# A change to a kernel

A Trainium2 kernel in raw Bass. Each change is traced through the code before it is run; then its result is given, and at the end why.

## The inputs

From the reference program:

~~~python
kernel_name = 'mk_xattn_seq_d2_seqx_r4_8b08bb'
~~~

The reference program's inputs, by name, type and shape:

~~~text
x: float32 [8, 112, 512]
ctx_2048: float32 [8, 375, 512]
mask_BxS2_bf1: bool [8, 375]
L0_xattn_ln1_w: float32 [512]
L0_xattn_ln1_b: float32 [512]
L0_xattn_q_w: float32 [512, 512]
L0_xattn_q_b: float32 [512]
L0_xattn_k_w: float32 [512, 512]
L0_xattn_k_b: float32 [512]
L0_xattn_v_w: float32 [512, 512]
L0_xattn_v_b: float32 [512]
L0_xattn_cproj_w: float32 [512, 512]
L0_xattn_cproj_b: float32 [512]
L0_xattn_ln2_w: float32 [512]
L0_xattn_ln2_b: float32 [512]
L0_xattn_fc_w: float32 [512, 2048]
L0_xattn_fc_b: float32 [2048]
L0_xattn_proj_w: float32 [2048, 512]
L0_xattn_proj_b: float32 [512]
L1_xattn_ln1_scale: float32 [512]
L1_xattn_ln1_offset: float32 [512]
L1_xattn_wq1: float32 [512, 2048]
L1_xattn_bq1: float32 [2048]
L1_xattn_wk1: float32 [512, 2048]
L1_xattn_bk1: float32 [2048]
L1_xattn_wv1: float32 [512, 2048]
L1_xattn_bv1: float32 [2048]
L1_xattn_wo1: float32 [2048, 512]
L1_xattn_bo1: float32 [512]
L1_xattn_bias_k1: float32 [1, 1, 16, 128]
L1_xattn_bias_v1: float32 [1, 1, 16, 128]
L1_xattn_ln2_scale: float32 [512]
L1_xattn_ln2_offset: float32 [512]
L1_xattn_wq2: float32 [512, 2048]
L1_xattn_bq2: float32 [2048]
L1_xattn_wk2: float32 [512, 2048]
L1_xattn_bk2: float32 [2048]
L1_xattn_wv2: float32 [512, 2048]
L1_xattn_bv2: float32 [2048]
L1_xattn_wo2: float32 [2048, 512]
L1_xattn_bo2: float32 [512]
L1_xattn_bias_k2: float32 [1, 1, 16, 128]
L1_xattn_bias_v2: float32 [1, 1, 16, 128]
L1_xattn_ln_mlp_scale: float32 [512]
L1_xattn_ln_mlp_offset: float32 [512]
L1_xattn_w_fc1: float32 [512, 2048]
L1_xattn_b_fc1: float32 [2048]
L1_xattn_w_fc2: float32 [2048, 512]
L1_xattn_b_fc2: float32 [512]
~~~

## The kernel

This version passes the check below. Parts that the changes do not touch are left out, as marked.

~~~python
from contextlib import ExitStack
import concourse.bass as bass
from concourse import mybir
F32 = mybir.dt.float32
F32R = mybir.dt.float32r
U8 = mybir.dt.uint8
ACT = mybir.ActivationFunctionType
ALU = mybir.AluOpType
AX_X = mybir.AxisListType.X
ds = bass.ds
P = 128
NB = 8
# ... lines 13 to 15 left out
D = 512
DT = D // P
# ... lines 18 to 24 left out
NT = 4
# ... lines 26 to 45 left out
BANDS = 4
# ... lines 47 to 86 left out
        self.batch = att.batch0 + blocks * NB + self.b
# ... lines 88 to 98 left out
        self.block_b = B_V0 if att.layer == 0 else B_L1 + 2 + PER_LAYER * a + group
# ... lines 100 to 130 left out
ATT0 = Attention(0, SUB0, 0, 0, 0)
ATT1 = Attention(1, 1, NB * NT, NB * NT * SUB0, NB)
def wait(eng, sem, value):
    if isinstance(value, int) and value <= 0:
        return
    eng.wait_ge(sem, value)
def build(nc, x_in, ctx_in, kd_in_all, mask_in, blocks_a, blocks_b, vec_a, vec_b, value_rows, value_bias_rows, row_bias, eye, out):
    q_scr = nc.dram_tensor("q_scratch", [GROUPS, NT, P, NB * P], F32).ap()
    o_scr = nc.dram_tensor("o_scratch", [GROUPS, NB, P, NT * LQ], F32).ap()
    ctx_scr = nc.dram_tensor("context", [NB, P, DT * KW], F32).ap()
    kd_scr = nc.dram_tensor("context_by_key_halves", [NB, DT, P, 2 * 3 * P], F32).ap()
    turned_scr = nc.dram_tensor("turned_probabilities", [2, P, BLOCKS * P], F32).ap()
    pex_scr = nc.dram_tensor("extra_probability", [2 * GROUPS, NB, NT * P], F32).ap()
    with ExitStack() as ctx:
        def sb(name, shape, dt=F32):
            return ctx.enter_context(nc.sbuf_tensor(name, shape, dt))
        def sem(name):
            return ctx.enter_context(nc.semaphore(name))
# ... lines 149 to 174 left out
        w_raw = [sb(f"w_raw_{s}", [P, DT, D]) for s in "ab"]
# ... lines 176 to 206 left out
        ps_y = [ps_k, ps_v, *ps_o]
        ps_c = [ps_v, ps_o[1]]
        ps_s0, ps_t0, ps_o0 = [*ps_s, ps_t[1], ps_o[1]], ps_t[0], ps_o[0]
        vecs_in, mask_in_sem = sem("vecs_in"), sem("mask_in")
        x_in_sem = [sem(f"x_in{i}") for i in range(2)]
        ctx_in_sem = [sem(f"ctx_in{i}") for i in range(2)]
        vec_t, vec_ev, vec_split, xv_diff = (sem(n) for n in ("vec_t", "vec_ev", "vec_split", "xv_diff"))
        cleared, warm = sem("cleared"), sem("warm")
        w_in = [sem(f"w_in_{s}") for s in "ab"]
        w_hi = [sem(f"w_hi_{s}") for s in "ab"]
        w_lo = [sem(f"w_lo_{s}") for s in "ab"]
        ln_stat, ln_agg, ln_std, ln_rstd, ln_xhat, ln_turn, ln_act, ln_hi, ln_lo = (
            sem("ln_" + n) for n in ("stat", "agg", "std", "rstd", "xhat", "turn", "act", "hi", "lo"))
        bias_in, bias_add = sem("bias_in"), sem("bias_add")
        q_mm, q_act, q_hi, q_lo = (sem("q_" + n) for n in ("mm", "act", "hi", "lo"))
        q_out = [sem(f"q_out{i}") for i in range(4)]
        q_in = [sem(f"q_in{i}") for i in range(2)]
        cs_hi, cs_lo = sem("cs_hi"), sem("cs_lo")
        k_mm, k_hi, k_lo, k_extra = sem("k_mm"), sem("k_hi"), sem("k_lo"), sem("k_extra")
        v_mm, v_ev = sem("v_mm"), sem("v_ev")
        ctx_out = sem("ctx_out")
        kd_in, kd_out, ct_in, turned_in, extra_out = (
            [sem(f"{n}{i}") for i in range(2)] for n in ("kd_in", "kd_out", "ct_in", "turned_in", "extra_out"))
        ck_in = [sem(f"ck_in{d}") for d in range(DT)]
        block_turn, blocks_out, t_hi = sem("block_turn"), sem("blocks_out"), sem("t_hi")
        last_turn, last_hi, last_lo = sem("last_turn"), sem("last_hi"), sem("last_lo")
        kd_hi, kd_lo = sem("kd_hi"), sem("kd_lo")
        t_lo, c_mm, c_hi, c_lo = sem("t_lo"), sem("c_mm"), sem("c_hi"), sem("c_lo")
        early_hi, early_lo = sem("early_hi"), sem("early_lo")
        extra_ev, extra_in, z_term, z_mm, z_ev = (
            sem(n) for n in ("extra_ev", "extra_in", "z_term", "z_mm", "z_ev"))
        z_out = [sem(f"z_out{i}") for i in range(2)]
        s_mm, s_max, s_exp, s_rcp, s_norm = (sem("s_" + n) for n in ("mm", "max", "exp", "rcp", "norm"))
        key_masked = sem("key_masked")
        t_mm, t_ev, av_mm = sem("t_mm"), sem("t_ev"), sem("av_mm")
        o_ev, o_lo = sem("o_ev"), sem("o_lo")
        p_in = [sem(f"p_in{i}") for i in range(len(OUT_CHUNKS))]
        p_hi, p_lo = sem("p_hi"), sem("p_lo")
        y_mm, x_add = sem("y_mm"), sem("x_add")
        h_mm, h_act, h_hi, h_lo = (sem("h_" + n) for n in ("mm", "act", "hi", "lo"))
        stored = sem("stored")
        act_waited, dve_waited, pool_waited, sp_waited = (sem(n + "_waited") for n in ("act", "dve", "pool", "sp"))
        block = ctx.enter_context(nc.Block())
        def schedule(eng, ln, contexts, query, attend_first, attend, project, mlp):
            ln(0, 0)
            contexts(ATT0, 0)
# ... lines 253 to 260 left out
            for a in range(0, 2):
                ln(2 + a, 5 * RT + 4 * RT * a)
                contexts(ATT1, a)
                for half in range(GROUPS // 2):
                    for slot, first in ((0, A_L1), (1, B_L1)):
# ... lines 266 to 268 left out
                        query(1, a, group, slot, PER_LAYER * a + half + first, 1 + 4 * a + group,
# ... lines 270 to 281 left out
        def pair_of(att, a, group, p, one_batch, final=False):
            for parity in range(2):
                one_batch(Place(att, a, group, p, parity, final))
        def batches_first(eng, prologue, one_batch):
            prologue(Place(ATT0, 0, 0, 0, 0))
            pair_of(ATT0, 0, 0, 0, one_batch)
            for p in range(1, PAIRS - 1):
                pair_of(ATT0, 0, 0, p, one_batch)
# ... lines 290 to 380 left out
        def has_pending(e):
            return not (isinstance(e, int) and e == 0)
        def pending(e):
            if isinstance(e, int) and e == 1:
# ... lines 385 to 420 left out
        def later_rows(norm):
            if norm is None:
                return {}
            if isinstance(norm, int) and norm == 0:
                return {0: (4,), 1: (5, 6)}
            return {0: (5,), 1: (6,)}
        def exists(slot, n):
            return not isinstance(n, int) or n < (N_A, N_B)[slot]
        def cols(att):
            return col_b if att.layer else col_a
        @block.sync
        def _(sp):
            def load_block(slot, n, columns=range(NT)):
                if not exists(slot, n):
# ... lines 435 to 441 stand in the diff
                wait(sp, bias_add, RT * e)
                sp.dma_start(bias_row[:], row_bias[ds(e, 1), :].partition_broadcast(P)).then_inc(bias_in, 16)
                sp.sem_inc(sp_waited, 1)
                if isinstance(e, int) and e == 1:
                    load_block(0, A_M0 + 1, [3])
                if isinstance(e, int) and e in (1, 4):
# ... lines 448 to 451 left out
            def load_context(place):
                wait(sp, cs_lo, DT * (place.batch - 1))
# ... lines 454 to 461 left out
            def load_by_key(place, d):
                wait(sp, c_mm, NT * (place.visit - 1) + d + 1)
                sp.sem_inc(sp_waited, 1)
                sp.dma_start(ckd[:, d, :].bitcast(F32), kd_scr[place.b, d]).then_inc(ck_in[d], 16)
            def contexts(att, a):
# ... lines 467 to 474 left out
                for parity in range(2):
                    load_whole(Place(att, a, 0, 0, parity))
                for d in range(DT):
                    load_by_key(Place(att, a, 0, 0, 0), d)
            def query(layer, a, group, slot, n, step, norm=None, between=None, pieces=range(2 * NT)):
                for i in pieces:
# ... lines 481 to 487 left out
                    if not layer and i == 4:
                        for j in range(4):
                            sp.wait_ge(q_out[j], 16)
                        load_q(Place(ATT0, 0, 0, 0, 0))
# ... lines 492 to 495 left out
            def load_q(place):
                wait(sp, s_mm, place.att.units_before(place.tile - NT))
                n = P if place.att.layer else LQ
                src = q_scr[place.group, :, :, place.b * n:(place.b + 1) * n].rearrange("t p r -> p t r")
                dst = q_by_layer[place.att.layer][place.parity][1].bitcast(F32).rearrange("p (t r) -> p t r", t=NT)
                sp.dma_start(dst, src).then_inc(q_in[place.parity], 16)
# ... lines 502 to 517 left out
            def land(group, a, part=range(len(OUT_CHUNKS))):
                for i in range(2):
                    sp.wait_ge(z_out[i], 16 * 2 * QUADS * (GROUPS * a + group + 1))
                for c in part:
# ... lines 522 to 524 left out
                    src = o_scr[group, b0:b0 + nb].rearrange("b p f -> p b f")
                    sp.sem_inc(sp_waited, 1)
                    sp.dma_start(landing(c).rearrange("p (b f) -> p b f", b=nb), src).then_inc(p_in[c], 16)
            def attend(a):
# ... lines 529 to 539 left out
                def load_extra(place):
                    first = place.quarter - 2
                    for i in range(2):
                        sp.wait_ge(extra_out[i], 16 * (place.pairs + first))
                    wait(sp, z_term, NT * place.quads)
                    sp.sem_inc(sp_waited, 1)
                    src = pex_scr[ds(place.block, 1), ds(place.b - 2 + first, 2)].rearrange("o b f -> o (b f)")
                    sp.dma_start(extra[:, 2 * first * NT * P:(2 * first + 2) * NT * P],
                                 src.partition_broadcast(P)).then_inc(extra_in, 16)
# ... lines 549 to 552 left out
                def load_turned(place):
                    sp.wait_ge(blocks_out, 16 * turned_batches(place) + 16)
                    wait(sp, c_mm, NT * (place.visit - 1))
                    sp.sem_inc(sp_waited, 1)
                    src = turned_scr[place.parity].rearrange("(i a) (s f) -> s a i f", i=BANDS, s=4)
                    for s in range(4):
                        rows = slice(SQUARE * s, SQUARE * (s + 1))
                        dst = pt[place.parity][1][rows, :].bitcast(F32).rearrange("a (i f) -> a i f", i=BANDS)
                        sp.dma_start(dst, src[s]).then_inc(turned_in[place.parity], 16)
# ... lines 562 to 576 left out
                def one_batch(place):
                    for t in range(NT):
# ... lines 579 to 602 left out
                        if place.fetches is not None:
                            load_block(place.fetches, (place.block_a, place.block_b)[place.fetches] + 1, [t])
# ... lines 605 to 614 left out
            def load_by_key_raw(fg):
                for parity in range(2):
                    src = kd_in_all[ds(2 * fg + parity, 1)].rearrange("o p f -> (o p) f")
                    sp.dma_start(ctx_raw[parity][:], src).then_inc(kd_in[parity], 16)
# ... lines 619 to 629 left out
            def mlp(m, fg, e, x0, norm=None, before=None):
                na, nb = mlp_block(m, fg)
                if m == 0:
                    for parity in range(2):
                        sp.wait_ge(kd_lo, 6 * fg + 3 * parity + 3)
                        sp.sem_inc(sp_waited, 1)
                        for s in range(2):
                            dst = kd_scr[2 * fg + parity, :, :, 3 * P * s:3 * P * (s + 1)].rearrange("d p f -> p d f")
                            src = pt[parity][s][:].bitcast(F32).rearrange("p (d f) -> p d f", d=DT)
                            sp.dma_start(dst, src).then_inc(kd_out[parity], 16)
                    if not (isinstance(fg, int) and fg == 3):
# ... lines 641 to 644 left out
                if isinstance(fg, int) and m == 1 and fg == 3:
                    for r in range(RT):
                        sp.wait_ge(x_add, x0 + r + 1)
                        sp.dma_start(out[r * P:(r + 1) * P, :], x[:, r, :]).then_inc(stored, 16)
                    sp.wait_ge(stored, 16 * RT)
            def load_x(i):
                r0, r1 = X_PARTS[i]
                src = x_in[r0 * P:r1 * P, :].rearrange("(r p) d -> p r d", p=P)
                sp.dma_start(x[:, r0:r1, :], src).then_inc(x_in_sem[i], 16)
            def load_first_block(slot):
                src = (blocks_a, blocks_b)[slot][0].rearrange("p (k n) -> p k n", k=DT)
                for c in range(DT):
                    sp.dma_start(w_raw[slot][:, c, :], src[:, c, :]).then_inc(w_in[slot], 16)
            load_context(Place(ATT0, 0, 0, 0, 0))
            load_first_block(1)
            sp.dma_start(ident[:], eye).then_inc(vecs_in, 16)
            sp.dma_start(prob[0][0:N_CA, 0:P], vec_a).then_inc(vecs_in, 16)
            sp.dma_start(prob[0][:, P:2 * P], vec_b).then_inc(vecs_in, 16)
            sp.dma_start(prob[0][0:32, 2 * P:3 * P], value_rows).then_inc(vecs_in, 16)
            sp.dma_start(prob[0][0:32, 3 * P:4 * P], value_bias_rows).then_inc(vecs_in, 16)
            load_x(0)
            load_first_block(0)
            load_x(1)
            load_context(Place(ATT0, 0, 0, 0, 1))
# ... lines 669 to 671 left out
        def _(pool):
            def split_lo(slot, n, subs=range(NT)):
                if not exists(slot, n):
                    return
                for s in subs:
                    pool.wait_ge(w_hi[slot], 4 * n + s + 1)
                    part = slice(s * P, (s + 1) * P)
                    pool.tensor_tensor(w[slot][1][:, :, part], w_raw[slot][:, :, part], w[slot][0][:, :, part],
# ... lines 680 to 685 stand in the diff
                        add_bias(r)
                    pool.wait_ge(ln_xhat, RT)
                    for r in range(4, RT):
                        add_bias(r)
                    context_lo(Place(ATT0, 0, 0, 0, 1))
                    return
                pool.wait_ge(ln_lo, RT * e + RT)
                split_lo(*pending(e)[0:2])
# ... lines 694 to 698 left out
            def context_lo(place):
                pool.wait_ge(cs_hi, place.batch + 1)
                for c in range(DT):
                    part = slice(c * KW, (c + 1) * KW)
                    pool.tensor_tensor(cs[place.parity][1][:, part], ctx_raw[place.parity][:, part],
                                       cs[place.parity][0][:, part], ALU.subtract).then_inc(cs_lo, 1)
            def whole_lo(place):
                pool.wait_ge(cs_hi, place.batch + 1)
                hi, lo = cs[place.parity]
                for c in range(DT):
                    part = slice(c * KW, (c + 1) * KW)
                    pool.tensor_tensor(lo[:, part], lo[:, part].bitcast(F32), hi[:, part], ALU.subtract).then_inc(cs_lo, 1)
# ... lines 711 to 716 left out
            def attend(a):
                def extra_key(place, t):
                    col = 16 * place.a + NT * place.group + t
                    wait(pool, s_mm, ATT1.units_before(place.tile + t - 1))
# ... lines 721 to 723 left out
                def turned_lo(place):
                    pool.wait_ge(t_hi, turned_batches(place) + 1)
                    for j in range(3):
                        hi, lo = (key_tile(s, place, j) for s in range(2))
                        pool.tensor_tensor(lo, lo.bitcast(F32), hi, ALU.subtract).then_inc(t_lo, 1)
# ... lines 729 to 733 left out
                def one_batch(place):
                    for t in range(NT):
# ... lines 736 to 742 left out
                        if place.split_column(t) is not None:
                            split_lo(0, place.block_a + 1, [place.split_column(t)])
                        split_lo(1, place.block_b, place.split_own(t))
                def epilogue(place):
                    split_lo(1, place.block_b + 1)
                batches(pool, a, prologue, one_batch, epilogue)
            def project(layer, a, group, slot, n, step, x0, norm=None):
                if layer and group + 1 < GROUPS:
                    split_lo(slot, n + 1)
            def mlp(m, fg, e, x0, norm=None, before=None):
                na, nb = mlp_block(m, fg)
                for part in range(6 if m == 0 else 0):
# ... lines 755 to 758 left out
                    pool.tensor_tensor(lo, raw, hi, ALU.subtract).then_inc(kd_lo, 1)
                split_lo(0, na + 1)
                if norm is None:
                    split_lo(1, nb + 1)
            pool.wait_ge(vec_split, 2)
            schedule(pool, ln, skip, skip, attend_first, attend, project, mlp)
        @block.scalar
        def _(act):
            def split_hi(slot, n, subs, free):
                if not exists(slot, n) or not subs:
                    return
                act.wait_ge(w_in[slot], 16 * NT * (n + 1))
                for s in subs:
                    if free:
                        act.wait_ge(*free(s))
                    act.activation(w[slot][0][:, :, s * P:(s + 1) * P], w_raw[slot][:, :, s * P:(s + 1) * P],
                                   ACT.Identity).then_inc(w_hi[slot], 1)
            def deviation(e, r):
                act.wait_ge(ln_agg, RT * e + r + 1)
                if isinstance(e, int) and (e, r) == (0, 0):
                    act.wait_ge(warm, 1)
                act.sem_inc(act_waited, 1)
                act.activation(std[:, r:r + 1], mean_var[:, r, 1:2], ACT.Sqrt, bias=eps_column[:, 0:1]).then_inc(ln_std, 1)
            def scaled(e, r):
                act.wait_ge(ln_turn, RT * e + r + 1)
                wait(act, ln_lo, RT * e + r - 1)
                act.sem_inc(act_waited, 1)
                for c in range(DT):
                    last = act.activation(o[r % 2][:, c * P:(c + 1) * P], ps_t[r % 2][:, c * P:(c + 1) * P], ACT.Identity,
                                          bias=col_a[:, ds(C_LN + 8 * e + 4 + c, 1)],
                                          scale=col_a[:, ds(C_LN + 8 * e + c, 1)])
                last.then_inc(ln_act, 1)
            def split_pending(e, subs):
                slot, n, products = pending(e)
# ... lines 793 to 812 stand in the diff
                    deviation(0, 6)
            def query(layer, a, group, slot, n, step, norm=None, between=None, pieces=range(2 * NT)):
                scale = float((HD1 if layer else HD0) ** -0.5)
                for i in pieces:
                    t, half = i % NT, i // NT
                    col = (N_CB1 * a + C_BQ1 if layer else C_BQ0) + NT * group + t
                    act.wait_ge(q_mm, 8 * step + i + 1)
# ... lines 820 to 822 left out
                    wait(act, q_out[place], 16 * (stores_before(place, layer, a, group) + (i // 2 if between else half)))
# ... lines 824 to 828 left out
                    act.activation(row, bank, ACT.Identity, scale=scale,
                                   bias=(col_b if layer else col_a)[:, ds(col, 1)]).then_inc(q_act, 1)
                    for row in later_rows(norm).get(i, ()):
                        scaled(norm, row)
                    if norm is not None and layer and i == 3:
                        split_pending(norm, range(4))
                    if half:
                        split_hi(slot, n + 1, [t], lambda s: (q_mm, 8 * step + NT + s + 1))
                    if between:
                        between(i)
                    if layer and group == GROUPS - 2 and i in (4, 6):
                        whole_hi(Place(ATT1, a, 0, 0, i // 2 - 2))
            def whole_hi(place):
                act.wait_ge(ct_in[place.parity], 16 * place.pairs + 16)
                hi, lo = (part[:, 0:DT * KW] for part in cs[place.parity])
                act.activation(hi, lo.bitcast(F32), ACT.Identity).then_inc(cs_hi, 1)
            def value_out(place, i):
                n = KEY_TILES[i][1]
                act.wait_ge(v_mm, 3 * place.batch + i + 1)
                wait(act, av_mm, place.tile - NT)
                act.activation(v[place.parity][0:n, i, :], ps_v[0:n, :], ACT.Identity).then_inc(v_ev, 1)
            def split_q(place):
                act.wait_ge(q_in[place.parity], 16 * place.same_parity + 16)
                halves = q_by_layer[place.att.layer][place.parity]
                act.activation(halves[0], halves[1].bitcast(F32), ACT.Identity).then_inc(q_hi, 1)
            def attend_first():
                def key_hi(place, t):
                    tile = place.tile + t
                    act.wait_ge(k_mm, tile + 1)
                    wait(act, s_mm, ATT0.units_before(tile - 1))
                    act.sem_inc(act_waited, 1)
                    act.activation(k[t % 2][0][:], key_bank(place, t)[:, 0:KW], ACT.Identity,
                                   bias=col_a[:, C_BK0 + t:C_BK0 + t + 1]).then_inc(k_hi, 1)
                def turned(place, t, j):
                    act.wait_ge(t_mm, place.unit + SUB0 * t + j + 1)
                    wait(act, av_mm, place.tile + t)
                    act.activation(prob_t[j][:], turn_bank(place, t, j)[:, 0:3 * LQ], ACT.Identity).then_inc(t_ev, 1)
# ... lines 866 to 870 left out
                def output_hi(place, t):
                    act.wait_ge(av_mm, place.tile + t + 1)
                    act.activation(act_t[0][:, t, ds(place.b * LQ, LQ)], ps_o0[:, 0:LQ], ACT.Identity,
                                   bias=col_a[:, C_BV0 + t:C_BV0 + t + 1]).then_inc(o_ev, 1)
                def prologue(place):
# ... lines 876 to 878 left out
                    for j in range(SUB0):
                        exp(place, 0, j)
                        if j == 0:
                            value_out(place.next(), 0)
# ... lines 883 to 967 left out
            def attend(a):
                def key_hi(place, t):
                    tile = place.tile + t
                    act.wait_ge(k_mm, tile + 1)
                    wait(act, s_mm, ATT1.units_before(tile - 1))
# ... lines 973 to 975 left out
                def turned_hi(place):
                    act.wait_ge(turned_in[place.parity], 64 * turned_of_parity(place) + 64)
                    act.activation(pt[place.parity][0][:], pt[place.parity][1][:].bitcast(F32),
                                   ACT.Identity).then_inc(t_hi, 1)
                def last_turned_hi(place, t):
# ... lines 981 to 983 left out
                    act.activation(last_place(0, place, t), last_turned(t), ACT.Identity).then_inc(last_hi, 1)
                def sum_hi(place, d):
# ... lines 986 to 988 left out
                    act.activation(sums[0][:, d, place.quarter * HALF:(place.quarter + 1) * HALF], ps_c[d % 2][:, 0:HALF],
                                   ACT.Identity).then_inc(c_hi, 1)
                def extra_term(place, t):
# ... lines 992 to 994 left out
                    wait(act, z_ev, NT * place.quads + t)
# ... lines 996 to 1057 left out
                def epilogue(place):
# ... lines 1059 to 1061 left out
                    act.activation(first_outputs_early(early[0]), landing(0).rearrange("p (b t r) -> p b t r", t=NT, r=LQ),
                                   ACT.Identity).then_inc(early_hi, 1)
# ... lines 1064 to 1070 left out
            def outputs_hi(a, group, *free):
                for c in range(len(OUT_CHUNKS)):
                    act.wait_ge(p_in[c], 16 * (GROUPS * a + group + 1))
                    act.wait_ge(*free[min(c, len(free) - 1)])
                    act.activation(chunk_place(0, group, c), landed_chunk(group, c), ACT.Identity).then_inc(p_hi, 1)
# ... lines 1076 to 1096 left out
            def mlp(m, fg, e, x0, norm=None, before=None):
                na, nb = mlp_block(m, fg)
                def by_key_hi(fg, part):
                    parity, cols = part // 3, slice(part % 3 * D, (part % 3 + 1) * D)
                    if part % 3 == 0:
                        act.wait_ge(kd_in[parity], 16 * fg + 16)
                        wait(act, kd_out[parity], 32 * fg)
                    raw = ctx_raw[parity][:, cols].rearrange("p (d n) -> p d n", d=DT)
                    act.activation(by_key_place(parity, part % 3, 0), raw, ACT.Identity).then_inc(kd_hi, 1)
                for c, (r0, nr) in enumerate(MLP_CHUNKS):
                    for f in range(4):
# ... lines 1108 to 1110 left out
                        wait(act, h_lo, u - 1)
# ... lines 1112 to 1142 left out
        def _(dve):
            def split_lo(slot, n, subs):
                if not exists(slot, n):
                    return
                for s in subs:
                    dve.wait_ge(w_hi[slot], 4 * n + s + 1)
                    part = slice(s * P, (s + 1) * P)
                    dve.tensor_tensor(w[slot][1][:, :, part], w_raw[slot][:, :, part], w[slot][0][:, :, part],
                                      ALU.subtract).then_inc(w_lo[slot], 1)
# ... lines 1152 to 1157 left out
            def measure(e, r):
                if isinstance(e, int) and e:
# ... lines 1160 to 1165 left out
            def normalized(e, r):
                dve.wait_ge(ln_rstd, RT * e + r + 1)
                wait(dve, ln_turn, RT * e + r - 1)
                if isinstance(e, int) and e == 1:
# ... lines 1170 to 1173 left out
                dve.tensor_scalar(row_place(e, r), x[:, r, :], mean_var[:, r, 0:1], rstd[:, r:r + 1],
                                  ALU.subtract, ALU.mult).then_inc(ln_xhat, 1)
            def halves(e, r):
# ... lines 1177 to 1180 left out
                dve.tensor_tensor(act_t[1][:, :, r * P:(r + 1) * P], z, act_t[0][:, :, r * P:(r + 1) * P],
                                  ALU.subtract).then_inc(ln_lo, 1)
            def columns():
                dve.wait_ge(vec_t, 1)
                dve.wait_ge(cleared, 2)
                dve.tensor_scalar(col_a[:, 0:NT], ps_t[0][:, 0:NT], float(HD0 ** -0.5), None, ALU.mult).then_inc(vec_ev, 1)
                dve.tensor_copy(col_a[:, NT:N_CA], ps_t[0][:, NT:N_CA]).then_inc(vec_ev, 1)
                by_layer = [t.rearrange("p (a c) -> p a c", a=2) for t in (col_b[:], ps_t[1][:, 0:P])]
                dve.tensor_scalar(by_layer[0][:, :, 0:16], by_layer[1][:, :, 0:16], float(HD1 ** -0.5), None,
                                  ALU.mult).then_inc(vec_ev, 1)
                dve.tensor_copy(by_layer[0][:, :, 16:N_CB1], by_layer[1][:, :, 16:N_CB1]).then_inc(vec_ev, 1)
                dve.wait_ge(vec_ev, 4)
# ... lines 1193 to 1195 left out
                dve.tensor_tensor(extra[1], by_layer[0][:, :, C_XK1:N_CB1], extra[0], ALU.subtract).then_inc(vec_split, 1)
                dve.wait_ge(vecs_in, 16 * 5)
                dve.tensor_tensor(key_add[0:32, 0:P], prob[0][0:32, 2 * P:3 * P], prob[0][0:32, 3 * P:4 * P],
                                  ALU.subtract).then_inc(xv_diff, 1)
            def ln(e, x0):
                if isinstance(e, int) and e == 0:
                    first = Place(ATT0, 0, 0, 0, 0)
                    def scale_rows(rows):
                        for r in rows:
                            reciprocal_deviation(0, r)
                            normalized(0, r)
                    def measure_rows(rows):
                        for r in rows:
                            statistics(0, r)
                        for r in rows:
# ... lines 1211 to 1217 stand in the diff
                    scale_rows((0, 1))
                    measure_rows((2, 3))
# ... lines 1220 to 1226 stand in the diff
                    dve.tensor_copy(extra_delta[:], ps_s[0][:, 0:32]).then_inc(vec_ev, 1)
                    dve.wait_ge(x_in_sem[1], 16)
                    measure_rows((4, 5))
                    scale_rows((4, 5))
                    measure_rows((6,))
                    scale_rows((6,))
# ... lines 1233 to 1235 left out
                elif not (isinstance(e, int) and e in (1, 4)):
                    halves(e, RT - 1)
            def query(layer, a, group, slot, n, step, norm=None, between=None, pieces=range(2 * NT)):
                for t in (i - NT for i in pieces if i >= NT):
                    if between:
                        between(t)
                    if layer or t < NT - 1:
                        split_lo(slot, n + 1, [t])
# ... lines 1244 to 1246 left out
            def first_context_lo(place):
                dve.wait_ge(cs_hi, place.batch + 1)
                for c in range(DT):
                    part = slice(c * KW, (c + 1) * KW)
                    dve.tensor_tensor(cs[place.parity][1][:, part], ctx_raw[place.parity][:, part],
                                      cs[place.parity][0][:, part], ALU.subtract).then_inc(cs_lo, 1)
            def contexts(att, a):
                if not att.layer:
                    context_hi(Place(att, a, 0, 0, 1))
            def split_q(place):
                dve.wait_ge(q_hi, place.batch + 1)
                hi, lo = q_by_layer[place.att.layer][place.parity]
                dve.tensor_tensor(lo, lo.bitcast(F32), hi, ALU.subtract).then_inc(q_lo, 1)
# ... lines 1260 to 1266 left out
            def attend_first():
                def key_lo(place, t):
                    dve.wait_ge(k_hi, place.tile + t + 1)
                    dve.scalar_tensor_tensor(out=k[t % 2][1][:], in0=key_bank(place, t)[:, 0:KW], scalar=col_a[:, C_BK0 + t:C_BK0 + t + 1],
                                             in1=k[t % 2][0][:], op0=ALU.add, op1=ALU.subtract).then_inc(k_lo, 1)
                def mask_keys(place):
                    dve.tensor_scalar(key_add[:], mask_u8[:, ds(place.b * LK, LK)], -1.0, LARGEST,
                                      ALU.add, ALU.mult).then_inc(key_masked, 1)
                    dve.wait_ge(key_masked, place.batch + 1)
                def masked_maximum(place, t, j):
# ... lines 1277 to 1280 left out
                    wait(dve, t_mm, unit - SUB0 + 1)
# ... lines 1282 to 1287 left out
                def output_lo(place, t):
                    rows = ds(place.b * LQ, LQ)
                    dve.wait_ge(o_ev, place.tile + t + 1)
                    dve.scalar_tensor_tensor(out=act_t[1][:, t, rows], in0=ps_o0[:, 0:LQ],
                                             scalar=col_a[:, C_BV0 + t:C_BV0 + t + 1], in1=act_t[0][:, t, rows],
                                             op0=ALU.add, op1=ALU.subtract).then_inc(o_lo, 1)
# ... lines 1294 to 1316 left out
                def one_batch(place):
                    for t in range(NT):
                        following = place.key(t + 1)
                        for j in range(SUB0):
# ... lines 1321 to 1334 left out
                            if (t, j) == (2, 0) and place.after(2):
                                wait(dve, k_mm, place.after(2).tile - NT)
# ... lines 1337 to 1353 left out
            def attend(a):
                def key_lo(place, t):
                    dve.wait_ge(k_hi, place.tile + t + 1)
                    dve.scalar_tensor_tensor(out=k[t % 2][1][:, 0:LK], in0=key_bank(place, t)[:, 0:LK],
                                             scalar=col_b[:, ds(place.column((C_BK0, C_BK1), t), 1)],
                                             in1=k[t % 2][0][:, 0:LK], op0=ALU.add, op1=ALU.subtract).then_inc(k_lo, 1)
# ... lines 1360 to 1363 left out
                def normalized_1(place, t):
# ... lines 1365 to 1374 left out
                    if t == 0:
                        wait(dve, blocks_out, 16 * (turned_batches(place) - (place.head and place.parity)))
                    dve.transpose(image(place).rearrange("p (s j t e) -> p t j s e", s=4, j=3, t=NT)[:, t],
                                  prob[buf][:, 0:BLOCKS * SQUARE].rearrange("p (j s e) -> p j s e", j=3, s=4)).then_inc(block_turn, 1)
                def last_turned_lo(place, t):
                    dve.wait_ge(last_hi, NT * a + t + 1)
                    dve.tensor_tensor(last_place(1, place, t), last_turned(t), last_place(0, place, t),
                                      ALU.subtract).then_inc(last_lo, 1)
                def sum_lo(place, d):
                    cols = slice(place.quarter * HALF, (place.quarter + 1) * HALF)
                    dve.wait_ge(c_hi, NT * place.visit + d + 1)
                    dve.tensor_tensor(sums[1][:, d, cols], ps_c[d % 2][:, 0:HALF], sums[0][:, d, cols],
                                      ALU.subtract).then_inc(c_lo, 1)
                def output(place, t):
                    dve.wait_ge(z_mm, NT * place.quads + t + 1)
                    dve.wait_ge(z_term, NT * place.quads + t + 1)
                    wait(dve, z_out[t % 2], 16 * (2 * place.quads + t // 2))
# ... lines 1392 to 1449 left out
            def outputs_lo(a, group, c):
                dve.wait_ge(p_hi, 3 * (GROUPS * a + group) + c + 1)
                dve.tensor_tensor(chunk_place(1, group, c), landed_chunk(group, c), chunk_place(0, group, c),
                                  ALU.subtract).then_inc(p_lo, 1)
            def add_y(r, e, x0, bank=None):
                dve.wait_ge(y_mm, x0 + r + 1)
                dve.wait_ge(bias_add, RT * e + r + 1)
                wait(dve, x_add, x0 + r + 1 - RT)
# ... lines 1458 to 1509 left out
            def mlp(m, fg, e, x0, norm=None, before=None):
                na, nb = mlp_block(m, fg)
                def hidden(c):
                    r0, nr = MLP_CHUNKS[c]
                    wait(dve, y_mm, x0)
                    for f in range(4):
# ... lines 1516 to 1520 left out
                        dve.tensor_tensor(lo, prob[f % 2][:, 0:nr], hi, ALU.subtract).then_inc(h_lo, 1)
# ... lines 1522 to 1560 left out
        def _(pe):
# ... lines 1562 to 1566 left out
            def turn_row(e, r):
                pe.wait_ge(ln_xhat, RT * e + r + 1)
                wait(pe, ln_act, RT * e + r - 1)
                if isinstance(e, int) and e == 0:
                    pe.wait_ge(vec_ev, 4)
# ... lines 1572 to 1574 left out
            def ln(e, x0):
                if isinstance(e, int) and e == 0:
                    first = Place(ATT0, 0, 0, 0, 0)
                    value(first, 0)
# ... lines 1579 to 1582 left out
                    value(first, 1)
                    turn_row(0, 2)
                    turn_row(0, 3)
                    value(first, 2)
# ... lines 1587 to 1593 left out
            def last_piece(place, t):
                if LAST_PIECE_PARTS[t][0] == 0:
                    pe.wait_ge(w_lo[1], 4 * (PER_LAYER * place.a + 1 + B_L1) + NT)
                    pe.wait_ge(q_act, 8 * 4 * (place.a + 1) + 5)
                query_products(1, 1, query_bank(7, skip), 3, 1, LAST_PIECE_PARTS[t])
            def query(layer, a, group, slot, n, step, norm=None, between=None, pieces=range(2 * NT)):
                for i in pieces:
# ... lines 1601 to 1603 left out
                    pe.wait_ge(w_lo[slot], 4 * n + t + 1)
                    wait(pe, q_act, 8 * step + i - (2 if between else 3))
# ... lines 1606 to 1612 left out
            def context_ready(place):
                pe.wait_ge(cs_hi, place.batch + 1)
                if not place.att.layer:
                    pe.wait_ge(cs_lo, DT * place.batch + DT)
            def key(place, t, part=(0, DT)):
                if part[0] == 0:
                    if t == 0:
                        context_ready(place)
                    pe.wait_ge(w_lo[0], 4 * place.block_a + t + 1)
                    if two_key_banks(place, t) and not place.att.layer:
                        pe.wait_ge(q_act, 7)
                    wait(pe, k_lo, place.tile + t - (1 if two_key_banks(place, t) else 0))
                for c in range(*part):
                    if t == 0 and place.att.layer:
                        pe.wait_ge(cs_lo, DT * place.batch + c + 1)
                    last = product(key_bank(place, t)[:, 0:KW],
                                   [w[0][s][:, c, t * P:(t + 1) * P] for s in range(2)],
                                   [cs[place.parity][s][:, c * KW:(c + 1) * KW] for s in range(2)],
                                   c == 0, c == DT - 1)
                if part[1] == DT:
                    last.then_inc(k_mm, 1)
            def value(place, i, start=0, end=DT):
# ... lines 1635 to 1644 stand in the diff
                if end == DT:
                    last.then_inc(v_mm, 1)
            def first_row(r, part=(0, NT)):
                if part[0] == 0:
                    pe.wait_ge(w_lo[1], 4 * B_O0 + 4)
                    pe.wait_ge(o_lo, NT * -(-(r + 1) * P // LQ))
# ... lines 1651 to 1663 left out
            def attend_first():
                def score_quad(place, t):
                    pe.wait_ge(k_lo, place.tile + t + 1)
                    if t == 0:
                        pe.wait_ge(q_lo, place.batch + 1)
                    wait(pe, s_max, place.unit + SUB0 * t)
# ... lines 1670 to 1676 left out
                def turn(place, t, j):
                    unit = place.unit + SUB0 * t + j
                    pe.wait_ge(s_norm, unit + 1)
                    if place.final and (t, j) == (0, 1):
                        pe.wait_ge(v_ev, 3 * place.batch + 3)
                    else:
                        wait(pe, t_ev, unit - 1 if place.final and t == 0 and j else unit)
# ... lines 1684 to 1687 left out
                def weighted(place, t):
                    if t == 0:
                        pe.wait_ge(v_ev, 3 * place.batch + 3)
                    wait(pe, o_lo, place.tile + t)
# ... lines 1692 to 1722 left out
            def attend(a):
                def scores(place, t):
# ... lines 1725 to 1727 left out
                    wait(pe, s_exp, unit - 1)
# ... lines 1729 to 1751 left out
                def head_output(place, t):
                    pe.wait_ge(w_lo[1], 4 * place.block_b + t + 1)
                    wait(pe, z_ev, NT * place.quads + max(t - 1, 0))
# ... lines 1755 to 1760 left out
                def prologue(place):
                    def between(i):
# ... lines 1763 to 1766 left out
                        if i == 4:
                            pe.wait_ge(q_lo, place.batch + 1)
# ... lines 1769 to 1772 left out
                def one_batch(place):
                    for t in range(NT):
                        for head in heads(place, t)[0:1]:
                            head_output(quad_before(place), head)
                        if t == 2 and not place.final:
                            pe.wait_ge(q_lo, place.batch + 2)
# ... lines 1779 to 1800 left out
            def bank_read(r, x0):
                before = r - 4 if r >= 4 else (r + 4 if r + 4 < RT else r) - RT
                wait(pe, x_add, x0 + before + 1)
# ... lines 1804 to 1809 left out
            def project(layer, a, group, slot, n, step, x0, norm=None):
# ... lines 1811 to 1819 left out
                pe.wait_ge(w_lo[slot], 4 * n + 4)
# ... lines 1821 to 1921 left out
~~~

## The check

Each version is built for the chip and then run in the instruction-level simulator with its race detector on. The run must end, and the outputs must be finite and agree with the reference within bounds. A version can fail by a data race, a semaphore race, a deadlock, NaN or inf, wrong values, a read of memory that it has not written, or a refusal by the build. The simulator fills memory that was never written with NaN and refuses most reads of bytes that still belong to an earlier tile.

## Change 1, to the kernel above

~~~diff
--- before.py
+++ after.py
@@ -435,7 +435,8 @@
                     return
                 src = (blocks_a, blocks_b)[slot][ds(n, 1)].rearrange("o p (k n) -> (o p) k n", k=DT)
                 for t in columns:
-                    wait(sp, w_lo[slot], 4 * (n - 1) + t + 1)
+                    first = isinstance(n, int) and (slot, n) == (1, 1)
+                    wait(sp, w_lo[slot], 4 if first else 4 * (n - 1) + t + 1)
                     part = slice(t * P, (t + 1) * P)
                     sp.dma_start(w_raw[slot][:, :, part], src[:, :, part]).then_inc(w_in[slot], 16)
             def ln(e, x0):
@@ -680,6 +681,7 @@
                                        ALU.subtract).then_inc(w_lo[slot], 1)
             def ln(e, x0):
                 if isinstance(e, int) and e == 0:
+                    split_lo(0, 0)
                     pool.wait_ge(bias_in, 16)
                     pool.wait_ge(ln_lo, 4)
                     for r in range(4):
@@ -793,20 +795,22 @@
                 split_hi(slot, n, subs, lambda s: (y_mm, products))
             def ln(e, x0):
                 if isinstance(e, int) and e == 0:
-                    split_hi(1, 0, range(4), None)
+                    for c in range(DT):
+                        act.wait_ge(w_in[1], 16 * (c + 1))
+                        act.activation(w[1][0][:, c, :], w_raw[1][:, c, :], ACT.Identity).then_inc(w_hi[1], 1)
+                    value_out(Place(ATT0, 0, 0, 0, 0), 0)
                     deviation(0, 0)
                     deviation(0, 1)
                     split_hi(0, 0, (0, 1), None)
+                    act.wait_ge(vec_ev, 4)
+                    scaled(0, 0)
                     deviation(0, 2)
                     deviation(0, 3)
-                    value_out(Place(ATT0, 0, 0, 0, 0), 0)
-                    act.wait_ge(vec_ev, 4)
-                    scaled(0, 0)
                     scaled(0, 1)
-                    split_hi(0, 0, (2, 3), None)
                     value_out(Place(ATT0, 0, 0, 0, 0), 1)
                     scaled(0, 2)
                     scaled(0, 3)
+                    split_hi(0, 0, (2, 3), None)
                     value_out(Place(ATT0, 0, 0, 0, 0), 2)
                     deviation(0, 4)
                     deviation(0, 5)
@@ -1211,7 +1215,10 @@
                             mean_variance(0, r)
                     context_hi(first)
                     first_context_lo(first)
-                    split_lo(1, 0, range(4))
+                    for c in range(DT):
+                        dve.wait_ge(w_hi[1], c + 1)
+                        dve.tensor_tensor(w[1][1][:, c, :], w_raw[1][:, c, :], w[1][0][:, c, :],
+                                          ALU.subtract).then_inc(w_lo[1], 1)
                     columns()
                     dve.wait_ge(x_in_sem[0], 16)
                     measure_rows((0, 1))
@@ -1220,7 +1227,6 @@
                     scale_rows((2, 3))
                     halves(0, 0)
                     halves(0, 1)
-                    split_lo(0, 0, range(4))
                     halves(0, 2)
                     halves(0, 3)
                     dve.wait_ge(vec_t, 2)
@@ -1635,10 +1641,13 @@
                 if start == 0:
                     if i == 0:
                         context_ready(place)
-                        pe.wait_ge(w_lo[1], 4 * place.block_b + 4)
+                        if place.batch:
+                            pe.wait_ge(w_lo[1], 4 * place.block_b + 4)
                     wait(pe, v_ev, 3 * place.batch + i)
                 k0, n = KEY_TILES[i]
                 for c in range(start, end):
+                    if place.batch == 0 and i == 0:
+                        pe.wait_ge(w_lo[1], c + 1)
                     last = product(ps_v[0:n, :],
                                    [cs[place.parity][s][:, c * KW + k0:c * KW + k0 + n] for s in range(2)],
                                    [w[1][s][:, c, :] for s in range(2)], c == 0, c == DT - 1)
~~~

### Trace

1. Hunks, in the diff's order.
   - SP `load_block`: for `(slot, n) == (1, 1)` every column waits `w_lo[1]` >= 4 instead of t+1. It touches `w_raw[1]`.
   - Pool `ln(0)`: gains `split_lo(0, 0)`, which writes `w[0][1]` and increments `w_lo[0]`.
   - ACT `ln(0)`: slot 1 block 0 is split by row chunk c, each chunk after `w_in[1]` >= 16*(c+1). `value_out(...,0)`, `scaled(0,0)` and the split of columns 2 and 3 of slot 0 move.
   - DVE, first place: `w[1][1]` is made by chunk, with `w_hi[1]` >= c+1 and one `w_lo[1]` increment each.
   - DVE, second place: `split_lo(0, 0, range(4))` is removed.
   - PE `value`: for batch 0, i = 0 the wait on `w_lo[1]` becomes c+1 inside the chunk loop.

2. SP `load_block(1, 1)`. The first block is now consumed by chunk, so a column of `w_raw[1]` crosses all four chunks. Could the load overwrite a chunk that DVE has not read? DVE increments `w_lo[1]` once per chunk, so 4 means that all four subtractions are done. Each followed ACT's read through `w_hi[1]` >= c+1. `4 if first` therefore covers both readers. For n = 2 the old formula gives 4+t+1, and block 1 is split by column again, so the totals agree: 4 increments per block.

3. Pool `split_lo(0, 0)`. It waits for `w_hi[0]` >= 1, 2, 3, 4, reads `w_raw[0]` and `w[0][0]`, and writes `w[0][1]`. All are SBUF, and this is the same instruction that Pool uses for later blocks.
   Two engines now increment `w_lo[0]`: Pool for block 0, and DVE for block 1. Can DVE's block 1 increments mix with Pool's? A block 1 split needs `w_hi[0]` >= 5. ACT gives that only after `w_in[0]` >= 128, and the four loads behind it wait for `w_lo[0]` >= 1, 2, 3, 4. Pool's four increments come first.

4. Can Pool's early wait stop the others? Pool needs `w_hi[0]` = 4, and ACT gives the last two after `scaled(0,3)`.
   - `scaled(0,3)` needs `ln_turn` >= 4 and `ln_lo` >= 2. `ln_lo` 2 comes from DVE `halves(0,1)`, which no longer has a slot 0 split ahead of `halves(0,2)`.
   - `ln_turn` 4 comes from PE `turn_row(0,3)`, which needs `ln_xhat` >= 4 and `ln_act` >= 2. DVE `normalized(0,3)` needs `ln_rstd` and `ln_turn` >= 2. ACT issues `deviation(0,3)` and `scaled(0,1)` earlier.
   - Pool waits `vec_split` 2 before its schedule, and DVE gives that in `columns()`.
   No printed DVE or PE wait before those points needs Pool's slot 0 work. No cycle appears here.

5. ACT's new order. `value_out(...,0)` now stands before `deviation(0,0)` and needs `v_mm` >= 1. PE's `value(first, 0)` needs `cs_hi`, `cs_lo` and `w_lo[1]` up to 4. DVE produces the context halves and then the four chunk results before `columns()`, needing from ACT only `w_hi[1]` 1 to 4, which ACT issued already.
   `scaled(0,0)` now stands before `deviation(0,2)`. It needs `ln_turn` 1, thus `ln_xhat` 1, thus `ln_std` 1 from `deviation(0,0)`, which is ahead of it. Row 2's deviation is not needed for that. `vec_ev` >= 4 comes from `columns()`. PE `value(first,1)` waits `v_ev` >= 1, and PE `turn_row(0,3)` wants `ln_act` 2, given before `value_out(...,1)`. This order also runs. PE lines 1579 to 1582 are left out and are not guessed at.

6. PE `value`, batch 0, i = 0. At c = 0 it waits `w_lo[1]` >= 1, at c = 3 >= 4. It reads `w[1][s][:, c, :]`, exactly the chunk that DVE's (c+1)th increment covers. All four increments come from DVE, a strict FIFO whose semaphore update fires on completion. The high half is covered through `w_hi[1]` >= c+1. i = 1 and 2 follow on the same queue. For batch 1 and later `4 * place.block_b + 4` is restored.

7. ACT's chunk waits. The producer is `load_first_block(1)`: four `sp.dma_start(w_raw[slot][:, c, :], src[:, c, :]).then_inc(w_in[slot], 16)` with nothing between them. All four can be in flight on the one semaphore `w_in[1]`.
   Does `w_in[1]` >= 16 show that chunk 0 landed? The old `split_hi(1, 0, ...)` waited `16 * NT` = 64, the sum of all four, so the order of completion did not matter. The new waits are 16, 32, 48 and 64.
   The Trainium skill, under DMA: Bandwidth & Descriptors, says that DMAs from one issuing engine do not complete in FIFO order, and that two in flight on one semaphore can fill each other's count. Its advice is one semaphore per in-flight slot.
   Trip c = 0: the value 16 can come from chunk 1's DMA, or from a mix of partial counts, while chunk 0 is still being written. ACT then reads `w_raw[1][:, 0, :]`. Trip c = 1: 32 can come from chunks 0 and 2. Trip c = 2: 48 can leave out chunk 2. Only c = 3 at 64 is unambiguous.

8. Does another line order these DMAs? `load_first_block` has no `sp.wait_ge` in its loop, and SP's issue order is not completion order. ACT's earlier waits add nothing about the chunks. The Place objects and `load_context` use `ctx_in_sem`, a different semaphore. Nothing closes the suspicion. Elsewhere the printed kernel gives each in-flight DMA its own semaphore (`ck_in[d]`, `p_in[c]`, `x_in_sem[i]`) or waits for the total (`vecs_in` 16*5, `turned_in` 64).

9. Weighing. Slot reuse, the Pool move, the ACT order and PE's chunk waits hold on the printed lines. The fault is the partial wait on `w_in[1]`, which any of several unordered increments can meet, almost at the start of the run. The unordered read of `w_raw[1]` against its DMA write follows from the same wait, so a data race report is the second possibility. In simulated time the chunks may well land in order, so wrong numbers are less likely than a detector report. The forecast is a semaphore race at ACT's first chunk waits.

Verdict before the run: it fails with a semaphore race (chance of passing: 10 in 100).

### Result

The version failed with a semaphore race.

~~~text
SemaphoreRace: Activation (I-5142) waits for semaphore $113 w_in_b >= 16, which can be met by SP (I-54) (incremented it to 16) and also by SP (I-57) (incremented it to 64): on hardware the wait may pass after either.
~~~

## Trying a fix

Step 7 found this. Activation I-5142 is the c = 0 wait, `w_in_b` >= 16; SP I-54 and I-57, likely the first and fourth chunk loads, raise that one semaphore to 16 and 64. Each chunk needs its own semaphore, and later `w_in[1]` totals must drop by 64.

~~~diff
--- before.py
+++ after.py
@@ -214,4 +214,5 @@
         cleared, warm = sem("cleared"), sem("warm")
         w_in = [sem(f"w_in_{s}") for s in "ab"]
+        w_first = [sem(f"w_first{c}") for c in range(DT)]
         w_hi = [sem(f"w_hi_{s}") for s in "ab"]
         w_lo = [sem(f"w_lo_{s}") for s in "ab"]
@@ -656,5 +657,5 @@
                 src = (blocks_a, blocks_b)[slot][0].rearrange("p (k n) -> p k n", k=DT)
                 for c in range(DT):
-                    sp.dma_start(w_raw[slot][:, c, :], src[:, c, :]).then_inc(w_in[slot], 16)
+                    sp.dma_start(w_raw[slot][:, c, :], src[:, c, :]).then_inc(w_first[c] if slot else w_in[slot], 16)
             load_context(Place(ATT0, 0, 0, 0, 0))
             load_first_block(1)
@@ -770,5 +771,5 @@
                 if not exists(slot, n) or not subs:
                     return
-                act.wait_ge(w_in[slot], 16 * NT * (n + 1))
+                act.wait_ge(w_in[slot], 16 * NT * (n + 1 - slot))
                 for s in subs:
                     if free:
@@ -797,5 +798,5 @@
                 if isinstance(e, int) and e == 0:
                     for c in range(DT):
-                        act.wait_ge(w_in[1], 16 * (c + 1))
+                        act.wait_ge(w_first[c], 16)
                         act.activation(w[1][0][:, c, :], w_raw[1][:, c, :], ACT.Identity).then_inc(w_hi[1], 1)
                     value_out(Place(ATT0, 0, 0, 0, 0), 0)
~~~

Each `w_first[c]` has one DMA, so 16 means that chunk c has landed. Slot 1's block n then ends at 64 * n on `w_in[1]`, which the new term in `split_hi` waits for; slot 0 is unchanged. Four more semaphores should fit. The main risk is a left-out wait on `w_in[1]` with the old total, which would deadlock, or a hidden fault in the reordered start. Both look less likely than a pass. Chance of passing: 84 in 100.

The patched version passed the check.

The run confirms the repair in the simulator; the patched version was not run on a chip. The patch cures the fault and keeps the chunked start: each `w_first[c]` counts one DMA. No overlap is given up; the cost is four semaphores, which the build accepted. The feared deadlock on an old `w_in[1]` total did not occur. Slot 0 needs no change, since `split_hi` still waits for its full 64. No hunk was tested alone.

## Why change 1 failed

The rule comes from the Trainium skill's page on DMA bandwidth and descriptors: completion is not FIFO per issuing engine, and DMAs in flight on one semaphore can fill each other's count. Before the change, `split_hi` protected the read by waiting `16 * NT * (n + 1)` = 64 for block 0. By that page a chip could read stale bytes of `w_raw[1]`; the failing version was not run on a chip.

The trace in hindsight. The forecast of a semaphore race was right. Steps 7 and 8 decided it and hold: the partial waits name no particular chunk, and no wait in the loop orders the loads. The data race named in step 9 as a second possibility would follow from the same wait; it was not reported. The patched version's pass supports, in the simulator, the conclusions of steps 2 to 6: slot reuse with `4 if first`, the slot 0 split on Pool, the new ACT order and PE's chunk waits. Step 5 left PE lines 1579 to 1582 open; the pass shows no deadlock there.

To carry over. When a wait for the total of several DMAs is split into waits for parts, check whether those DMAs can be in flight together on one semaphore; if so, a partial count names no particular DMA. Give each part its own semaphore and lower the later totals on the old one to match, or issue each load only after the one before it has completed.
